# A change to a kernel

A Trainium2 kernel in Tile. Each change is traced through the code before it is run; then its result is given, and at the end why.

## The inputs

The reference program's inputs, by name, type and shape:

~~~text
x: float32 [8, 256, 512]
ctx_2048: float32 [8, 256, 512]
L0_xattn_Wq: float32 [512, 512]
L0_xattn_Wk: float32 [128, 512]
L0_xattn_Wv: float32 [128, 512]
L0_xattn_Wfc: float32 [512, 512]
L0_xattn_bfc: float32 [512]
L0_ffn_gate_w: float32 [32, 512]
L0_ffn_Wg: float32 [32, 512, 192]
L0_ffn_Wu: float32 [32, 512, 192]
L0_ffn_Wd: float32 [32, 192, 512]
L0_ffn_cWg: float32 [16, 512, 128]
L0_ffn_cWu: float32 [16, 512, 128]
L0_ffn_cWd: float32 [16, 128, 512]
~~~

## The kernel

This version passes the check below. Parts that the changes do not touch are left out, as marked.

~~~python
from functools import partial
from contextlib import ExitStack, nullcontext
import concourse.bass as bass
import concourse.tile as tile
from concourse import mybir
from concourse.ap import dram_disjoint_views
from concourse.masks import make_identity
from concourse._compat import with_exitstack
F32 = mybir.dt.float32
I32 = mybir.dt.int32
U32 = mybir.dt.uint32
AF = mybir.ActivationFunctionType
ALU = mybir.AluOpType
AX = mybir.AxisListType
P = 128
B, S, E = 8, 256, 512
HEADS, GROUPS, HD = 32, 8, 16
NT = B * S // P
KC = E // P
NE, NCH, TOPK = 32, 16, 4
SMALL_SCALE = 0.05
LN_EPS = 1e-5
AHEAD, AHEAD_OF = 2, B - 2
CAPS = [352] + [320] * 3 + [304] * 4 + [288] * 4 + [272] * 5 + [256] * 2 + [240] * 6
CAPS += [224] * 3 + [208, 192, 160, 128]
RANKS = [len(CAPS) - 1, len(CAPS) - 2] + list(range(len(CAPS) - 2))
SHARES = [CAPS[r] for r in RANKS]
NS = (max(CAPS) + P - 1) // P
HALF, QUARTER = P // 2, P // 4
DRAINS = (7, 15, 23)
WARM = 24
MAXT = B * S
NO_ONE = NS * P
class InOrder:
    def __init__(self, tc, engine):
        self.tc, self.engine, self.last = tc, engine, None
    def __getattr__(self, name):
        instruction = getattr(self.engine, name)
        def issue(*args, **kwargs):
            this = instruction(*args, **kwargs)
            if self.last is not None:
                self.tc.add_manual_dep(
                    this.ins, self.last.ins.name,
                    mybir.DependencyInfo(mybir.DependencyClass.NoSync, mybir.DependencyReason.SCHED_ONLY),
                    reason="its slot comes later",
                )
            self.last = this
            return this
        return issue
@with_exitstack
def xattn_moe(ctx: ExitStack, tc, x, ctxT, wqT, wkT, wvT, wfcT, bfc, gateT, wx, ws, out):
    nc = tc.nc
    pe, dve, act = (InOrder(tc, e) for e in (nc.tensor, nc.vector, nc.scalar))
    const = ctx.enter_context(tc.tile_pool(name="const", bufs=1))
    small = ctx.enter_context(tc.tile_pool(name="small", bufs=4))
    xn_all = nc.dram_tensor("xn_all", (B * S + NO_ONE, E), F32, kind="Internal").ap()
    lists = nc.dram_tensor("lists", (NE * MAXT, 2), F32, kind="Internal").ap()
    tbl_i = nc.dram_tensor("tbl_i", (P, 2), I32, kind="Internal").ap()
    tbl_f = nc.dram_tensor("tbl_f", (P, 1), F32, kind="Internal").ap()
    list_views = dram_disjoint_views(lists, NT * TOPK)
    ident = const.tile([P, P], F32, tag="ident", name="ident")
    make_identity(nc, ident)
    ones = const.tile([P, P], F32, tag="ones", name="ones")
    dve.memset(ones, 1.0)
    taken = const.tile([P, NE], F32, tag="taken", name="taken")
    dve.memset(taken, 0.0)
    block = const.tile([P, 2], F32, tag="block", name="block")
    free = const.tile([P, 2], F32, tag="free", name="free")
    ident_b = ident.rearrange("p (i r d) -> p i r d", r=2, d=HD)
    for r in range(2):
        dve.tensor_reduce(block[:, r : r + 1], ident_b[:, :, r, :], AX.XY, ALU.add)
        dve.tensor_reduce(free[:, r : r + 1], ident_b[:, :, 1 - r, 0], AX.X, ALU.add)
    mhalf = const.tile([P, 1], F32, tag="mhalf", name="mhalf")
    nc.gpsimd.memset(mhalf, -0.5)
    gate_sb = const.tile([P, KC, NE], F32, tag="gate", name="gate_sb")
    fills = []
    def counting(name, n, step, per_partition, base=0):
        i = const.tile([P, n], I32, tag=f"{name}_i", name=f"{name}_i")
        nc.gpsimd.iota(i, [[step, n]], base=base, channel_multiplier=per_partition)
        f = const.tile([P, n], F32, tag=f"{name}_f", name=f"{name}_f")
        fills.append(lambda: dve.tensor_copy(f, i))
        return i, f
    token_i = const.tile([P, NT], I32, tag="token", name="token_i")
    nc.gpsimd.iota(token_i, [[P, NT]], base=NO_ONE, channel_multiplier=1)
    _, part_f = counting("part", 1, 0, 1)
    _, col_f = counting("col", P, 1, 0)
    iota_e = col_f[:, :NE]
    _, base_f = counting("base", NE, MAXT, 0)
    _, edge_f = counting("edge", MAXT // P, P, 0)
    earlier = const.tile([P, P], F32, tag="earlier", name="earlier")
    fills.append(lambda: dve.tensor_scalar(earlier, col_f, part_f, None, ALU.is_gt))
    nothing = const.tile([P, E], F32, tag="nothing", name="nothing")
    ys = ctx.enter_context(tc.tile_pool(name="ys", bufs=1))
    ls = ctx.enter_context(tc.tile_pool(name="ls", bufs=6))
    no_one = const.tile([NE, NO_ONE, 2], F32, tag="no_one", name="no_one")
    caps = const.tile([P, NE], F32, tag="caps", name="caps")
    units = [
        [const.tile([P, NS * P], F32, tag=f"{n}{i}", name=f"{n}{i}") for n in "atb"]
        for i in range(2)
    ]
    def fill():
        for f in fills:
            f()
        for i in range(NE):
            if i == 0 or CAPS[i] != CAPS[i - 1]:
                nc.gpsimd.memset(caps[:, i:], float(CAPS[i]))
        for u in units[0] + units[1]:
            nc.gpsimd.memset(u, 0.0)
    def fill_blanks():
        dve.memset(nothing, 0.0)
        dve.memset(no_one, 0.0)
        nc.gpsimd.iota(
            no_one[:, :, 0].bitcast(I32), [[1, NO_ONE]], base=0, channel_multiplier=0
        )
    with ExitStack() as att:
        a6 = att.enter_context(tc.tile_pool(name="a6", bufs=6))
        aq = att.enter_context(tc.tile_pool(name="aq", bufs=3))
        a2 = att.enter_context(tc.tile_pool(name="a2", bufs=2))
        a1 = att.enter_context(tc.tile_pool(name="a1", bufs=1))
        a3 = att.enter_context(tc.tile_pool(name="a3", bufs=3))
        aw = att.enter_context(tc.tile_pool(name="aw", bufs=1))
        bw = att.enter_context(tc.tile_pool(name="bw", bufs=1))
        b3 = att.enter_context(tc.tile_pool(name="b3", bufs=3))
        b2 = att.enter_context(tc.tile_pool(name="b2", bufs=2))
        ax = att.enter_context(tc.tile_pool(name="ax", bufs=8))
        ps_s = att.enter_context(tc.tile_pool(name="ps_s", bufs=1, space=bass.MemoryType.PSUM))
        ps_t = att.enter_context(tc.tile_pool(name="ps_t", bufs=1, space=bass.MemoryType.PSUM))
        ps_m = att.enter_context(tc.tile_pool(name="ps_m", bufs=4, space=bass.MemoryType.PSUM))
        acc = {}
        def statistics(src, n):
            st = small.tile([P, 6], F32, tag="st", name=f"st{n}")
            latest["seen"] = dve.bn_stats(st, src)
            mv = small.tile([P, 2], F32, tag="mv", name=f"mv{n}")
            dve.bn_aggr(mv, st)
            ve = small.tile([P, 1], F32, tag="ve", name=f"ve{n}")
            dve.tensor_scalar(ve, mv[:, 1:2], LN_EPS, None, ALU.add)
            rstd = small.tile([P, 1], F32, tag="rstd", name=f"rstd{n}")
            latest["rstd"] = nc.gpsimd.tensor_tensor(rstd, ve, mhalf, ALU.pow)
            return mv, rstd
        def scaled(dst, src, of):
            mv, rstd = of
            latest["scaled"] = dve.tensor_scalar(
                dst, src, mv[:, 0:1], rstd, ALU.subtract, ALU.mult
            )
        later = []
        def hold(load):
            if passed:
                tc.add_manual_dep(
                    load.ins, passed[-1].ins.name,
                    mybir.DependencyInfo(mybir.DependencyClass.Sync, mybir.DependencyReason.DATA),
                    reason="earlier loads go first",
                )
        passed, latest = [], {}
        def load_x(b):
            for t in (2 * b, 2 * b + 1):
                acc[t] = ax.tile([P, E], F32, tag="acc", name=f"acc{t}")
                hold(nc.sync.dma_start(out=acc[t], in_=x[t * P : (t + 1) * P, :]))
        def load_ctx(b, queue=nc.sync):
            t = b3.tile([P, KC, S], F32, tag="ctx", name=f"ctx_{b}")
            latest["load"] = queue.dma_start(
                out=t, in_=ctxT[b].rearrange("p (kc n) -> p kc n", kc=KC)
            )
            return t
        wq_sb = bw.tile([P, KC, E], F32, tag="wq", name="wq_sb")
        wk_sb = bw.tile([P, KC, P], F32, tag="wk", name="wk_sb")
        wv_sb = bw.tile([P, KC, P], F32, tag="wv", name="wv_sb")
        wfc_sb = aw.tile([P, KC, E], F32, tag="wfc", name="wfc_sb")
        bfc_sb = aw.tile([P, E], F32, tag="bfc", name="bfc_sb")
        for t, queue in ((0, nc.sync), (1, nc.scalar)):
            acc[t] = ax.tile([P, E], F32, tag="acc", name=f"acc{t}")
# ... lines 171 to 174 left out
        with tc.issue_after(latest["load"].ins):
            act.activation(small.tile([P, 1], F32, tag="warm", name="warm"), ones[:, :1], AF.Exp)
        pm = ps_m.tile([P, KC, P], F32, tag="pm", name="pm_warm")
        for i in range(WARM):
            pe.transpose(pm[:, i % KC, :], ident, ident)
        mixers = [aw.tile([P, 2, GROUPS, 32], F32, tag=f"va{i}", name=f"va{i}") for i in range(3)]
        def clear_values():
            clear = nc.gpsimd.memset(mixers[0], 0.0)
            tc.add_manual_dep(
# ... lines 184 to 209 left out
        def norm(t):
            xns[t] = b2.tile([P, E], F32, tag=f"xn{t % 2}", name=f"xn_{t}")
            of = statistics(acc[t], f"a{t}")
            def scale():
                scaled(xns[t], acc[t], of)
                nc.gpsimd.tensor_tensor(acc[t], acc[t], bfc_sb, ALU.add)
            later.append(scale)
        def project(b):
            xT = b2.tile([P, KC, S], F32, tag="xT", name=f"xT_{b}")
            qT = [aq.tile([P, KC, S], F32, tag=f"qT{r}", name=f"qT_{b}_{r}") for r in range(2)]
            kT = a2.tile([P, 2, S], F32, tag="kT", name=f"kT_{b}")
            k1 = b3.tile([P, 2, S], F32, tag="k1", name=f"k1_{b}")
# ... lines 222 to 224 left out
            def turn_x(i):
                t = 2 * b + i
                pm = ps_m.tile([P, KC, P], F32, tag="pm", name=f"pmx_{t}")
                for c in range(KC):
                    pe.transpose(pm[:, c, :], xns[t][:, c * P : (c + 1) * P], ident)
                (dve.tensor_copy if t == 1 else act.copy)(xT[:, :, i * P : (i + 1) * P], pm)
            def keys():
                pm = ps_m.tile([P, S], F32, tag="pm", name=f"pmk_{b}")
# ... lines 233 to 240 left out
                def bare():
                    for r in range(2):
                        act.activation(kT[:, r, :], pm, AF.Copy, scale=block[:, r : r + 1])
                def with_ones():
                    act.activation(
                        k1[:, 0, :], pm, AF.Identity, scale=block[:, 0:1], bias=free[:, 0:1]
                    )
                    dve.tensor_scalar(
                        k1[:, 1, :], pm, block[:, 1:2], free[:, 1:2], ALU.mult, ALU.add
                    )
# ... lines 251 to 255 left out
            def values():
                pm = ps_m.tile([P, 2, P], F32, tag="pm", name=f"pmv_{b}")
                for i in range(2):
                    for kc in range(KC):
                        pe.matmul(
                            pm[:, i, :],
                            lhsT=c_sb[:, kc, i * P : (i + 1) * P],
                            rhs=wv_sb[:, kc, :],
                            start=(kc == 0),
                            stop=(kc == KC - 1),
                        )
                act.copy(v[:, :, :, :HD], pm.rearrange("p i (g d) -> p i g d", d=HD))
            def queries(c):
                pm = ps_m.tile([P, S], F32, tag="pm", name=f"pmq_{b}_{c}")
                for kc in range(KC):
                    pe.matmul(
                        pm,
                        lhsT=wq_sb[:, kc, c * P : (c + 1) * P],
                        rhs=xT[:, kc, :],
                        start=(kc == 0),
                        stop=(kc == KC - 1),
                    )
                for r in range(2):
                    act.activation(qT[r][:, c, :], pm, AF.Copy, scale=1.0 / HD**0.5)
# ... lines 280 to 285 left out
        def scores(k, i):
# ... lines 287 to 289 left out
            if i == 0:
                maxima[k] = a2.tile([P, 2, 2, 2, 4], F32, tag="mx", name=f"mx_{k}")
            home = ps_t if 8 * k + i < LAG and i % 2 else ps_s
            sc = home.tile([P, 2, 2, S], F32, tag="st" if home is ps_t else "sc", name=f"sc_{k}_{i}")
# ... lines 294 to 307 left out
        def shift(k):
# ... lines 309 to 311 left out
            pm = ps_m.tile([16, 2, P], F32, tag="pm", name=f"pmn_{k}")
# ... lines 313 to 316 left out
            mT = a2.tile([16, S], F32, tag="mT", name=f"mT_{k}")
# ... lines 318 to 325 left out
        def soft(k, i):
# ... lines 327 to 329 left out
            pT = a6.tile([P, 2, 2 * S], F32, tag="pT", name=f"pT_{k}_{i}")
            weights[k, r, kh, hf] = pT
            home = ps_s if 8 * k + i + LAG >= 16 * B and i % 2 else ps_t
            st = home.tile([P, 2, 2 * S], F32, tag="sc" if home is ps_s else "st", name=f"st_{k}_{i}")
# ... lines 334 to 344 left out
        def mix(k, r):
            b, c = divmod(k, 2)
            v = ready[b][3]
            po = ps_m.tile([P, 2 * S], F32, tag="pm", name=f"po_{k}_{r}")
# ... lines 349 to 357 left out
            turned = a2.tile([P, 2 * S // 32, 32], F32, tag="os", name=f"os_{k}_{r}")
            dve.transpose(turned.rearrange("p n g -> p (n g)"), po)
            def divide():
                if r == 0:
                    mixed[k] = a2.tile([P, 2 * S // 32, 2, HD], F32, tag="o", name=f"o_{k}")
                rr = small.tile([P, 2 * S // 32], F32, tag="rr", name=f"rr_{k}_{r}")
                dve.reciprocal(rr, turned[:, :, HD])
                dve.tensor_tensor(
                    mixed[k][:, :, r, :],
                    turned[:, :, :HD],
                    rr.unsqueeze(2).to_broadcast([P, 2 * S // 32, HD]),
                    ALU.mult,
                )
                if r:
                    later.append(back)
            def back():
                oT = a1.tile([P, 2, S], F32, tag=f"oT{c}", name=f"oT_{k}")
                dve.transpose(
                    oT.rearrange("p j q -> p (j q)"),
                    mixed.pop(k).rearrange("p n r d -> p (n r d)"),
                )
                mixed[b, "oT", c] = oT
            later.append(divide)
        def finish(t):
            box = {}
            tok = slice(t % 2 * P, t % 2 * P + P)
            def fc(h):
                half = slice(h * (E // 2), (h + 1) * (E // 2))
                pm = ps_m.tile([P, E // 2], F32, tag="pm", name=f"pmf_{t}_{h}")
# ... lines 387 to 397 left out
                row = box["row"] = a3.tile([P, E], F32, tag="row", name=f"row_{t}")
                def stats():
                    of = statistics(acc[t], f"f{t}")
                    act.dma_start(out=out[NO_ONE + t * P :][:P], in_=acc[t])
                    def scale():
                        scaled(row, acc[t], of)
                        later.append(
                            lambda: act.dma_start(out=xn_all[NO_ONE + t * P :][:P], in_=row)
                        )
                    later.append(scale)
                later.append(stats)
            def turn_h():
                pm = ps_m.tile([P, KC, P], F32, tag="pm", name=f"pmh_{t}")
                for c in range(KC):
                    pe.transpose(pm[:, c, :], box["row"][:, c * P : (c + 1) * P], ident)
                hT = a2.tile([P, KC, P], F32, tag="hT", name=f"hT_{t}")
                act.copy(hT, pm)
                box["hT"] = hT
            def route():
                pm = ps_m.tile([P, NE], F32, tag="pm", name=f"pmr_{t}")
# ... lines 418 to 425 left out
                lg = small.tile([P, NE], F32, tag="lg", name=f"lg_{t}")
                dve.tensor_copy(lg, pm)
                top = small.tile([P, 8], F32, tag="top", name=f"top_{t}")
                dve.max(top, lg)
                nmx = small.tile([P, 1], F32, tag="nmx", name=f"nmx_{t}")
                dve.tensor_scalar(nmx, top[:, 0:1], -1.0, None, ALU.mult)
                ex = small.tile([P, TOPK], F32, tag="ex", name=f"ex_{t}")
                wsum = small.tile([P, 1], F32, tag="wsum", name=f"wsum_{t}")
                hot = small.tile([P, TOPK, NE], F32, tag="hot", name=f"hot_{t}")
                sel = small.tile([P, NE], F32, tag="sel", name=f"sel_{t}")
                def select():
                    act.activation(ex, top[:, :TOPK], AF.Exp, bias=nmx, accum_out=wsum)
                    which = small.tile([P, 8], U32, tag="which", name=f"which_{t}")
                    dve.max_index(which, top, lg)
                    e4 = small.tile([P, TOPK], F32, tag="e4", name=f"e4_{t}")
                    dve.tensor_copy(e4, which[:, :TOPK])
                    dve.tensor_tensor(
                        hot,
                        e4.unsqueeze(2).to_broadcast([P, TOPK, NE]),
                        iota_e.unsqueeze(1).to_broadcast([P, TOPK, NE]),
                        ALU.is_equal,
                    )
                    dve.tensor_reduce(sel, hot.rearrange("p k e -> p e k"), AX.X, ALU.add)
                later.append(select)
                box.update(hot=hot, sel=sel, ex=ex, wsum=wsum)
            def place():
                hot, sel, ex = box["hot"], box["sel"], box["ex"]
                pm = ps_m.tile([P, NE], F32, tag="pm", name=f"pmp_{t}")
                pe.matmul(pm, lhsT=ones, rhs=taken, start=True, stop=False)
                pe.matmul(pm, lhsT=earlier, rhs=sel, start=False, stop=True)
                place = small.tile([P, NE], F32, tag="place", name=f"place_{t}")
                dve.tensor_tensor(place, pm, base_f, ALU.add)
                dve.tensor_tensor(taken, taken, sel, ALU.add)
                ent = small.tile([P, TOPK, 2], F32, tag="ent", name=f"ent_{t}")
# ... lines 460 to 462 left out
                rw = small.tile([P, 1], F32, tag="rw", name=f"rw_{t}")
# ... lines 464 to 468 left out
                slot = small.tile([P, TOPK], F32, tag="slot", name=f"slot_{t}")
                dve.tensor_reduce(slot, hot, AX.X, ALU.add)
                slot_i = small.tile([P, TOPK], I32, tag="slot_i", name=f"slot_i_{t}")
# ... lines 472 to 483 left out
        def ranked(name, took=None):
            pm = ps_m.tile([NE, 1], F32, tag="pm", name=f"pm_{name}")
# ... lines 486 to 488 left out
            pr = ps_m.tile([NE, NE], F32, tag="pm", name=f"pm_{name}s")
# ... lines 490 to 492 left out
            count = const.tile([NE, 1], F32, tag=name, name=name)
            dve.tensor_copy(count, pm)
            key = const.tile([NE, 1], F32, tag="key", name=f"key_{name}")
# ... lines 496 to 498 left out
            more = const.tile([NE, NE], F32, tag="more", name=f"more_{name}")
# ... lines 500 to 503 left out
            def rest():
                rank = const.tile([NE, 1], F32, tag="rank", name=f"rank_{name}")
                dve.tensor_reduce(rank, more, AX.X, ALU.add)
                at_rank = const.tile([NE, NE], F32, tag="at_rank", name=f"at_rank_{name}")
                dve.tensor_scalar(at_rank, iota_e[:NE], rank, None, ALU.is_equal)
                return count, rank, at_rank
            return rest
        first_ones = {}
        def count_ahead():
            first_ones["ranks"] = ranked("so_far")
        def rank_ahead():
            count, rank, at_rank = first_ones["ranks"]()
            done = const.tile([NE, 1], F32, tag="done", name="done_ahead")
            dve.tensor_scalar(done, rank, float(AHEAD), None, ALU.is_lt)
            dve.scalar_tensor_tensor(done, count, float(S), done, ALU.min, ALU.mult)
            took = const.tile([NE, NE], F32, tag="took", name="took")
            dve.tensor_scalar(took, ident[:NE, :NE], done, -1.0, ALU.mult, ALU.mult)
            first_ones.update(at_rank=at_rank, done=done, took=took)
        def choose_ahead():
            pm = ps_m.tile([1, NE], F32, tag="pm", name="pm_ahead")
            pe.matmul(pm, lhsT=part_f[:NE], rhs=first_ones["at_rank"], start=True, stop=True)
            order = const.tile([1, AHEAD], I32, tag="order_ahead", name="order_ahead")
            dve.tensor_copy(order, pm[:, :AHEAD])
            first_ones["order"] = order
        def fetch_ahead():
# ... lines 529 to 534 left out
            for n, e in enumerate(experts):
                li = const.tile([P, S // P, 2], F32, tag=f"li_ahead{n}", name=f"li_ahead{n}")
# ... lines 537 to 541 left out
            for n, e in enumerate(experts):
                def load(tile, source, lo, hi):
                    nc.sync.dma_start(
                        out=tile[:, : hi - lo],
                        in_=source[bass.ds(e, 1), :, lo:hi].rearrange("o p n -> (o p) n"),
                    )
                    return tile
                def flat(pool, tag, size, of):
                    return pool.tile([P, size], F32, tag=tag, name=f"{of}_ahead{n}")
# ... lines 551 to 574 left out
        def gather_ahead():
            for n in range(AHEAD):
                rows = [b2.tile([P, E], F32, tag=f"xn{j}", name=f"ahead{n}_{j}") for j in range(2)]
# ... lines 578 to 587 left out
        def ahead(n):
# ... lines 589 to 592 left out
            xT = [ax.tile([P, half, S], F32, tag="acc", name=f"xT_ahead{n}_0")]
            xT.append(
                nothing.rearrange("p (c n) -> p c n", c=half) if n
                else ax.tile([P, half, S], F32, tag="acc", name=f"xT_ahead{n}_1")
# ... lines 597 to 599 left out
            def turn(kc):
                pm = ps_m.tile([P, S], F32, tag="pm", name=f"pmt_ahead{n}_{kc}")
                for j in range(2):
                    pe.transpose(
                        pm[:, j * P : (j + 1) * P], rows[j][:, kc * P : (kc + 1) * P], ident
                    )
                dst = xT[kc // half][:, kc % half, :]
                if n or kc % 2:
                    act.copy(dst, pm)
                else:
                    dve.tensor_copy(dst, pm)
            def sum_of(name):
                if n:
                    return ps_m.tile([P, S], F32, tag="pm", name=f"pm_ahead{n}_{name}")
                if name in ("g", "us"):
                    pool, tag = (ps_s, "sc") if name == "g" else (ps_t, "st")
                    sums["home"] = pool.tile([P, 4, S], F32, tag=tag, name=f"home_{name}")
                return sums["home"][:, {"g": 0, "u": 1, "ug": 2, "gs": 3, "us": 0}[name], :]
            def product(name, cols):
                sums[name] = sum_of(name)
                for kc in range(KC):
                    pe.matmul(
                        sums[name], lhsT=cols[kc], rhs=xT[kc // half][:, kc % half, :],
                        start=(kc == 0), stop=(kc == KC - 1),
                    )
            def gated():
                sg = b3.tile([P, 2, S], F32, tag="k1", name=f"sg_ahead{n}")
                act.activation(sg[:, 0, :], sums["g"], AF.Silu)
                dve.tensor_tensor(a[:, :S], sg[:, 0, :], sums["u"], ALU.mult)
                steps["sg"] = sg
            def gated_tail():
                st = steps["sg"][:HALF, 1, :]
                act.activation(st, sums["ug"][HALF:], AF.Silu)
                for j in range(2):
                    tok = slice(j * P, (j + 1) * P)
                    dve.tensor_tensor(
                        at[j * HALF : (j + 1) * HALF, tok], st[:, tok], sums["ug"][:HALF, tok],
                        ALU.mult,
                    )
            def gated_small():
                ss = steps["sg"][:, 0, :]
                act.activation(ss, sums["gs"], AF.Silu)
                dve.scalar_tensor_tensor(
                    b[:, :S], ss, SMALL_SCALE, sums["us"], ALU.mult, ALU.mult
                )
            def second():
                toks = [slice(j * P, (j + 1) * P) for j in range(2)]
                py = [ps_m.tile([P, E], F32, tag="pm", name=f"py_ahead{n}_{j}") for j in range(2)]
# ... lines 648 to 655 left out
                for j in range(2):
                    y = ys.tile([P, E], F32, tag=f"y{n}{j}", name=f"y_ahead{n}_{j}")
# ... lines 658 to 670 left out
        LAG = 10
# ... lines 672 to 716 left out
        def put_off():
            now = later[:]
            later.clear()
            for step in now:
                step()
# ... lines 722 to 737 left out
        def run(s, what):
# ... lines 739 to 747 left out
            elif kind == "tile":
                norm(int(rest[0]))
            elif kind == "this":
                projects[b][rest[0]]()
            elif kind == "next":
                if b + 1 < B:
                    if b + 1 not in projects:
                        projects[b + 1] = project(b + 1)
                    projects[b + 1][rest[0]]()
            else:
                b -= {"done": 1, "late": 2}[kind]
                if 0 <= b < B:
                    t = 2 * b + int(rest[0])
                    if t not in finishes:
                        finishes[t] = finish(t)
                    finishes[t][rest[1]]()
        for s in range(16 * B + LAG + 1):
            k, i = divmod(s, 8)
            if s == 16 * B + LAG:
# ... lines 767 to 769 left out
                early[0]["us"]()
            if i == 0 and 0 < k <= 2 * B:
                shift(k - 1)
            if k < 2 * B:
# ... lines 774 to 778 left out
            for what in special.get(s, slots[slot]):
                if not (b == B and what.startswith("done")):
                    run(s, what)
            if s in idle:
                pm = ps_m.tile([P, KC, P], F32, tag="pm", name=f"idle_{s}")
                for c in range(idle[s]):
                    pe.transpose(pm[:, c % KC, :], ident, ident)
            if s == 18:
                fill_blanks()
                hold(nc.sync.dma_start(
                    out=lists.rearrange("(e n) c -> e n c", e=NE)[:, :NO_ONE, :], in_=no_one
                ))
                hold(nc.sync.dma_start(
                    out=lists.rearrange("(e n) c -> e n c", e=NE)[:, NO_ONE : NO_ONE + S, :],
                    in_=no_one[:, :S, :],
                ))
                hold(nc.sync.dma_start(
                    out=xn_all[:NO_ONE, :].rearrange("(j p) r -> p j r", p=P),
                    in_=nothing.unsqueeze(1).to_broadcast([P, NS, E]),
                ))
            if s in do_ahead:
                with tc.issue_after(latest["moved"].ins), tc.issue_after(latest["rstd"].ins):
                    do_ahead[s]()
            if slot == 4 and b + 2 < B:
                load_x(b + 2)
                ctxs[b + 2] = load_ctx(b + 2)
                hold(latest["load"])
        last = [finish(t) for t in (NT - 2, NT - 1)]
        def ending(i, name):
            last[i][name]()
            put_off()
            put_off()
# ... lines 811 to 826 left out
        for step in early[1]["turn"][2:]:
            step()
        assert not later
        count, _, at_rank = ranked("count", first_ones["took"])()
        pm = ps_m.tile([1, NE], F32, tag="pm", name="pm_order")
        pe.matmul(pm, lhsT=part_f[:NE], rhs=at_rank, start=True, stop=True)
        pr = ps_m.tile([1, NE], F32, tag="pm", name="pm_begin")
        pe.matmul(pr, lhsT=first_ones["done"], rhs=at_rank, start=True, stop=True)
        order = const.tile([1, NE], I32, tag="order", name="order")
        dve.tensor_copy(order, pm)
        begin_f = const.tile([1, NE], F32, tag="begin_f", name="begin_f")
        dve.tensor_copy(begin_f, pr)
        dve.scalar_tensor_tensor(begin_f, pm, float(MAXT), begin_f, ALU.mult, ALU.add)
        begin = const.tile([1, NE], I32, tag="begin", name="begin")
# ... lines 841 to 854 left out
    wts = ctx.enter_context(tc.tile_pool(name="wts", bufs=4, reuse_waits="tile"))
    m1 = ctx.enter_context(tc.tile_pool(name="m1", bufs=1, reuse_waits="tile"))
    m2 = ctx.enter_context(tc.tile_pool(name="m2", bufs=2, reuse_waits="tile"))
    m3 = ctx.enter_context(tc.tile_pool(name="m3", bufs=3, reuse_waits="tile"))
    m6 = ctx.enter_context(tc.tile_pool(name="m6", bufs=6, reuse_waits="tile"))
    ps_x = ctx.enter_context(tc.tile_pool(name="ps_x", bufs=2, reuse_waits="tile", space=bass.MemoryType.PSUM))
    ps_u = ctx.enter_context(tc.tile_pool(name="ps_u", bufs=3, reuse_waits="tile", space=bass.MemoryType.PSUM))
    ps_y = ctx.enter_context(tc.tile_pool(name="ps_y", bufs=3, reuse_waits="tile", space=bass.MemoryType.PSUM))
    def large_of(e_r, n):
        wm = wts.tile([P, 5 * E], F32, tag="wm", name=f"wm_{n}")
        load = nc.sync.dma_start(out=wm, in_=wx[bass.ds(e_r, 1), :, :].rearrange("o p n -> (o p) n"))
        if n == 1:
            tc.add_manual_dep(
                load.ins, gathers[1].ins.name,
                mybir.DependencyInfo(mybir.DependencyClass.Sync, mybir.DependencyReason.DATA),
                reason="the rows go first",
            )
        return wm
    def small_of(e_r, n):
        sm = wts.tile([P, 3 * E], F32, tag="sm", name=f"sm_{n}")
        loads.append(nc.sync.dma_start(out=sm, in_=ws[bass.ds(e_r, 1), :, :].rearrange("o p n -> (o p) n")))
        return sm
    def weights_of(e_r, n):
        return large_of(e_r, n), small_of(e_r, n)
    def list_of(entries, n, ns, few=False):
        li = ls.tile([P, NS + 1, 2], F32, tag="li", name=f"li_{n}")
        held["lists", n] = nc.sync.dma_start(
            out=li[:, :ns, :], in_=entries.rearrange("(j p) c -> p j c", p=P)
        )
        if few:
            nc.sync.dma_start(out=li[HALF:, NS, :], in_=entries[(ns - 1) * P :][:HALF])
        return li
    gathers = {}
    def tokens_of(li, n, ns):
        rows = m3.tile([P, NS, E], F32, tag="rows", name=f"rows_{n}")
        for j in range(ns):
            gathers[n] = nc.gpsimd.indirect_dma_start(
                out=rows[:, j, :],
                out_offset=None,
                in_=xn_all,
                in_offset=bass.IndirectOffsetOnAxis(ap=li[:, j, 0:1].bitcast(I32), axis=0),
            )
        return rows
    def tiles_of(w):
        sizes = [min(P, w - i) for i in range(0, w, P)]
        lots = [
            "" if m > HALF or len(sizes) == 1 else "few" if m > QUARTER else "very few"
            for m in sizes
        ]
        full = lots.count("")
        for j in range(full - full % 2):
            lots[j] = "second" if j % 2 else "first"
        return list(zip(sizes, lots))
    def turned(n, rows, ns):
        xT = m2.tile([P, KC, NS * P], F32, tag="xT", name=f"exT_{n}")
        def chunk(kc):
            pt = ps_x.tile([P, NS * P], F32, tag="pt", name=f"ept_{n}_{kc}")
            for j in range(ns):
                tensor.transpose(
                    pt[:, j * P : (j + 1) * P], rows[:, j, kc * P : (kc + 1) * P], ident
                )
            if kc % 2:
                nc.scalar.copy(xT[:, kc, : ns * P], pt[:, : ns * P])
            else:
                nc.vector.tensor_copy(xT[:, kc, : ns * P], pt[:, : ns * P])
        return xT, chunk
    def inner(n, xT, wm, sm, acts, w, between=lambda kc: None):
        a, at, b = acts
        up = wm[:, : 3 * E].rearrange("p (kc n) -> p kc n", kc=KC)
        us = sm[:, : 2 * E].rearrange("p (kc n) -> p kc n", kc=KC)
        def product(cols, name):
            pu = ps_u.tile([P, NS * P], F32, tag="pu", name=f"pu_{n}_{name}")
            for kc in range(KC):
                tensor.matmul(
                    pu[:, :w], lhsT=cols(kc), rhs=xT[:, kc, :w],
                    start=(kc == 0), stop=(kc == KC - 1),
                )
            return pu
        g = product(lambda kc: up[:, kc, 0:P], "g")
        sg = m3.tile([P, NS * P], F32, tag="sg", name=f"sg_{n}")
        nc.scalar.activation(sg[:, :w], g[:, :w], AF.Silu)
        between(0)
        u = product(lambda kc: up[:, kc, P : 2 * P], "u")
        nc.vector.tensor_tensor(a[:, :w], sg[:, :w], u[:, :w], ALU.mult)
        between(1)
        ug = product(lambda kc: up[:, kc, 2 * P : 3 * P], "ug")
        st = m3.tile([HALF, NS * P], F32, tag="st", name=f"st_{n}")
        nc.scalar.activation(st[:, :w], ug[HALF:, :w], AF.Silu)
        for j, (m, lot) in enumerate(tiles_of(w)):
            tok = slice(j * P, j * P + m)
            half = slice(HALF, P) if lot == "second" else slice(0, HALF)
            nc.vector.tensor_tensor(at[half, tok], st[:, tok], ug[:HALF, tok], ALU.mult)
        between(2)
        g = product(lambda kc: us[:, kc, 0:P], "gs")
        sg = m3.tile([P, NS * P], F32, tag="sg", name=f"ss_{n}")
        nc.scalar.activation(sg[:, :w], g[:, :w], AF.Silu)
        between(3)
        u = product(lambda kc: us[:, kc, P : 2 * P], "us")
        nc.vector.scalar_tensor_tensor(
            b[:, :w], sg[:, :w], SMALL_SCALE, u[:, :w], ALU.mult, ALU.mult
        )
    def down(n, acts, wm, sm, li, weight, w):
        a, at, b = acts
        wa, wt, wb = wm[:, 3 * E : 4 * E], wm[:, 4 * E :], sm[:, 2 * E :]
        stores = []
        py = {}
        tiles = tiles_of(w)
        def evict(j):
            m, lot = tiles[j]
            y = m6.tile([P, E], F32, tag="y", name=f"y_{n}_{j}")
            if lot == "few":
                y2 = m2.tile([HALF, E], F32, tag="y2", name=f"y2_{n}_{j}")
# ... lines 967 to 972 left out
            elif lot == "very few":
                y2 = m2.tile([QUARTER, E], F32, tag="y2", name=f"y2_{n}_{j}")
# ... lines 975 to 993 left out
        for j, (m, lot) in enumerate(tiles):
            tok = slice(j * P, (j + 1) * P)
            py[j] = ps_y.tile([P, E], F32, tag="py", name=f"py_{n}_{j}")
# ... lines 997 to 1030 left out
    def beyond():
        ps = m1.tile([NE, NE], F32, tag="tmp", name="tmp")
        nc.vector.tensor_tensor(ps, at_rank, caps[:NE], ALU.mult)
        has = m1.tile([NE, 4], F32, tag="has", name="has")
# ... lines 1035 to 1039 left out
        over = m1.tile([NE, 1], F32, tag="over", name="over")
        nc.vector.tensor_tensor(over, has[:, 1:2], has[:, 2:3], ALU.subtract)
        steps = MAXT // P
        edge = m1.tile([NE, steps], F32, tag="edge", name="edge")
        nc.vector.tensor_scalar(edge, edge_f[:NE], over, None, ALU.is_lt)
        extra = m1.tile([NE, 1], F32, tag="extra", name="extra")
        nc.vector.tensor_reduce(extra, edge, AX.X, ALU.add)
        pm = ps_x.tile([NE, 1], F32, tag="pt", name="pm_first")
        nc.tensor.matmul(pm, lhsT=earlier[:NE, :NE], rhs=extra, start=True, stop=True)
        nc.vector.tensor_copy(has[:, 3:4], pm)
        ends_at = m1.tile([NE, 1], F32, tag="ends_at", name="ends_at")
        nc.vector.tensor_tensor(ends_at, has[:, 3:4], extra, ALU.add)
        pm = ps_x.tile([P, 1], F32, tag="pt", name="pm_total")
        nc.tensor.matmul(pm, lhsT=ones[:NE], rhs=extra, start=True, stop=True)
        total = m1.tile([P, 1], I32, tag="total", name="total")
        nc.vector.tensor_copy(total, pm)
        whose = m1.tile([NE, P], F32, tag="whose", name="whose")
# ... lines 1057 to 1060 left out
        pm = ps_x.tile([P, 4], F32, tag="pt", name="pm_whose")
        nc.tensor.matmul(pm, lhsT=whose, rhs=has, start=True, stop=True)
        of = m1.tile([P, 4], F32, tag="of", name="of")
        nc.vector.tensor_copy(of, pm)
        lo = m1.tile([P, 2], F32, tag="lo", name="lo")
# ... lines 1066 to 1069 left out
        nc.vector.scalar_tensor_tensor(
            lo[:, 1:2], of[:, 1:2], float(P), lo[:, 0:1], ALU.subtract, ALU.min
        )
        ended = m1.tile([P, 1], F32, tag="ended", name="ended")
        nc.vector.tensor_tensor(ended, lo[:, 0:1], lo[:, 1:2], ALU.subtract)
        pair_i = m1.tile([P, 2], I32, tag="pair_i", name="pair_i")
# ... lines 1076 to 1079 left out
        nc.vector.tensor_copy(pair_i[:, 1:2], lo[:, 1:2])
        nc.sync.dma_start(out=tbl_f, in_=ended)
        nc.sync.dma_start(out=tbl_i, in_=pair_i)
        line = m1.tile([1, P, 2], I32, tag="line", name="line")
        nc.sync.dma_start(out=line, in_=tbl_i.rearrange("(o n) c -> o n c", o=1))
        return total, line
    ns_of = [(c + P - 1) // P for c in SHARES]
    held = {}
    loads = []
    def numbers(i):
        with tc.issue_after(loads[-1].ins) if i > 3 else nullcontext():
            held["expert", i] = nc.sync.value_load(
                order[0:1, RANKS[i] : RANKS[i] + 1], min_val=0, max_val=NE - 1
            )
            held["row", i] = nc.sync.value_load(
                begin[0:1, RANKS[i] : RANKS[i] + 1], min_val=0, max_val=NE * MAXT - NS * P
            )
    def fetch_list(i):
        if i < NE:
            if i > 3:
                numbers(i)
            held["list", i] = list_of(
                lists[bass.ds(held["row", i], ns_of[i] * P), :], i, ns_of[i],
                tiles_of(SHARES[i])[-1][1] == "few",
            )
    def fetch_weights(i):
        if i < NE:
            held["weights", i] = weights_of(held["expert", i], i)
    def fetch_tokens(i):
        if i < NE:
            held["tokens", i] = tokens_of(held["list", i], i, ns_of[i])
    before = []
    def in_turn(stores):
        for j, s in enumerate(stores):
            for t in stores[:j]:
                tc.declare_no_dep(s.ins, t.ins, reason="different tokens")
            for t in before:
                tc.add_manual_dep(
                    s.ins, t.ins.name,
                    mybir.DependencyInfo(mybir.DependencyClass.Sync, mybir.DependencyReason.DATA),
                    reason="the same tokens",
                )
        before[:] = stores
    def behind(instruction):
        return tc.issue_after(instruction.ins)
    def add_ahead(n):
        in_turn([
            nc.gpsimd.indirect_dma_start(
                out=out,
                out_offset=bass.IndirectOffsetOnAxis(
                    ap=first_ones["li", n][:, j, 0:1].bitcast(I32), axis=0
                ),
                in_=y,
                in_offset=None,
                compute_op=ALU.add,
            )
            for j, y in enumerate(first_ones["y", n])
        ])
    for i in range(4):
# ... lines 1139 to 1141 left out
    fetch_tokens(0)
    with behind(held["lists", 3]):
        fetch_weights(0)
    fetch_tokens(1)
    fetch_weights(1)
    fetch_weights(2)
    tensor = pe
    now = turned(0, held["tokens", 0], ns_of[0])
    for kc in range(KC):
        now[1](kc)
    with behind(gathers[1]):
        fetch_tokens(2)
    with behind(gathers[2]):
        add_ahead(0)
    with behind(before[-1]):
        fetch_tokens(3)
    with behind(gathers[3]):
        add_ahead(1)
    for i in range(NE):
        if i > 0:
            fetch_tokens(i + 3)
        fetch_weights(i + 3)
        fetch_list(i + 4)
        wm, sm = held["weights", i]
        acts = units[i % 2]
        tensor = nc.tensor if i else pe
        if i + 1 < NE:
            then = turned(i + 1, held["tokens", i + 1], ns_of[i + 1])
            inner(i, now[0], wm, sm, acts, SHARES[i], then[1])
        else:
            inner(i, now[0], wm, sm, acts, SHARES[i])
        now = then
        li = held["list", i]
        with behind(gathers[min(i + 3, NE - 1)]):
            stores = down(i, acts, wm, sm, li, lambda j: li[:, j, 1:2], SHARES[i])
        in_turn(stores)
        if i in DRAINS:
            with behind(stores[-1]):
                nc.gpsimd.drain()
        if i == 2:
            total, line = beyond()
    n_extra = nc.values_load(total[0:1, 0:1], min_val=0, max_val=TOPK * NT)
    with tc.For_i(0, n_extra, 1) as i:
        at = line.rearrange("o n c -> o (n c)")
        e_r = nc.sync.value_load(at[:, bass.ds(i * 2, 1)], min_val=0, max_val=NE - 1)
        row_r = nc.sync.value_load(
            at[:, bass.ds(i * 2 + 1, 1)], min_val=0, max_val=NE * MAXT - P
        )
        li = list_of(lists[bass.ds(row_r, P), :], "l", 1)
        wm, sm = weights_of(e_r, "l")
        rows = tokens_of(li, "l", 1)
        ed = m1.tile([P, 1], F32, tag="led", name="led")
        nc.sync.dma_start(out=ed, in_=tbl_f[bass.ds(i, 1), :].to_broadcast([P, 1]))
        weight = m1.tile([P, 1], F32, tag="weight", name="weight")
        nc.vector.scalar_tensor_tensor(
            weight, part_f, ed, li[:, 0, 1:2], ALU.is_ge, ALU.mult
        )
        xT, chunk = turned("l", rows, 1)
        for kc in range(KC):
            chunk(kc)
        inner("l", xT, wm, sm, units[0], P)
        last = down("l", units[0], wm, sm, li, lambda j: weight, P)
        for t in before:
            tc.add_manual_dep(
                last[0].ins, t.ins.name,
                mybir.DependencyInfo(mybir.DependencyClass.Sync, mybir.DependencyReason.DATA),
                reason="the same tokens",
            )
def kernel(**inputs):
    import numpy as np
    import concourse.bacc as bacc
    from concourse.bass_utils import run_bass_kernel_spmd
    def turned(a):
        return np.ascontiguousarray(np.asarray(a).T)
    def heads(a, *order):
        a = a.reshape(E, 4, 2, 2, 2, HD)
        return np.ascontiguousarray(a.transpose(order).reshape(E, E))
    def rows_first(a):
        n, _, w = a.shape
        return a.reshape(n, KC, P, w).transpose(0, 2, 1, 3)
    def chunks(a):
        flat = rows_first(a.reshape(-1, E, a.shape[-1]))
        return np.ascontiguousarray(flat.reshape(*a.shape[:-2], P, -1))
    def first_layer(*blocks):
        return rows_first(np.concatenate(blocks, axis=2)).reshape(NE, P, -1)
# ... lines 1227 to 1231 left out
    given = {
        "x": np.ascontiguousarray(np.asarray(inputs["x"]).reshape(B * S, E)),
        "ctxT": chunks(np.asarray(inputs["ctx_2048"]).transpose(0, 2, 1)),
        "wqT": chunks(
            heads(turned(inputs["L0_xattn_Wq"]), 0, 3, 4, 1, 2, 5)
            .reshape(E, 2, E // 2).transpose(1, 0, 2)
        ),
        "wkT": chunks(turned(inputs["L0_xattn_Wk"])),
        "wvT": chunks(turned(inputs["L0_xattn_Wv"])),
        "wfcT": chunks(turned(heads(np.asarray(inputs["L0_xattn_Wfc"]), 0, 3, 4, 1, 2, 5))),
        "bfc": np.ascontiguousarray(inputs["L0_xattn_bfc"]),
        "gateT": chunks(turned(inputs["L0_ffn_gate_w"])),
        "wx": np.ascontiguousarray(
            np.concatenate([large, d[:, :P], np.tile(d[:, P:], (1, 2, 1))], axis=2)
# ... lines 1246 to 1250 left out
    for name, a in given.items():
        arrays[f"in_{name}_dram"] = a
        args.append(
            nc.dram_tensor(
# ... lines 1255 to 1257 left out
    args.append(nc.dram_tensor("out_dram", (B * S + NO_ONE, E), F32, kind="ExternalOutput").ap())
# ... lines 1259 to 1263 left out
~~~

## The check

Each version is built for the chip and then run in the instruction-level simulator with its race detector on. The run must end, and the outputs must be finite and agree with the reference within bounds. A version can fail by a data race, a semaphore race, a deadlock, NaN or inf, wrong values, a read of memory that it has not written, or a refusal by the build. The simulator fills memory that was never written with NaN and refuses most reads of bytes that still belong to an earlier tile. Tile gives a tile its slot at its first write; tiles of one tag take their slots in the order in which the code first writes them, while other ready work may be reordered; a deadlock over slots is found when the kernel is built.

## Change 1, to the kernel above

~~~diff
--- before.py
+++ after.py
@@ -9,6 +9,7 @@
 F32 = mybir.dt.float32
 I32 = mybir.dt.int32
 U32 = mybir.dt.uint32
+U16 = mybir.dt.uint16
 AF = mybir.ActivationFunctionType
 ALU = mybir.AluOpType
 AX = mybir.AxisListType
@@ -27,10 +28,13 @@
 SHARES = [CAPS[r] for r in RANKS]
 NS = (max(CAPS) + P - 1) // P
 HALF, QUARTER = P // 2, P // 4
+FIRST_TURNED = 6
 DRAINS = (7, 15, 23)
 WARM = 24
 MAXT = B * S
 NO_ONE = NS * P
+def halves_of(a):
+    return a.bitcast(U16).rearrange("p (n two) -> p two n", two=2)
 class InOrder:
     def __init__(self, tc, engine):
         self.tc, self.engine, self.last = tc, engine, None
@@ -54,6 +58,7 @@
     const = ctx.enter_context(tc.tile_pool(name="const", bufs=1))
     small = ctx.enter_context(tc.tile_pool(name="small", bufs=4))
     xn_all = nc.dram_tensor("xn_all", (B * S + NO_ONE, E), F32, kind="Internal").ap()
+    xn_split = nc.dram_tensor("xn_split", (B * S + NO_ONE, 2 * E), U16, kind="Internal").ap()
     lists = nc.dram_tensor("lists", (NE * MAXT, 2), F32, kind="Internal").ap()
     tbl_i = nc.dram_tensor("tbl_i", (P, 2), I32, kind="Internal").ap()
     tbl_f = nc.dram_tensor("tbl_f", (P, 1), F32, kind="Internal").ap()
@@ -92,6 +97,8 @@
     nothing = const.tile([P, E], F32, tag="nothing", name="nothing")
     ys = ctx.enter_context(tc.tile_pool(name="ys", bufs=1))
     ls = ctx.enter_context(tc.tile_pool(name="ls", bufs=6))
+    a3 = ctx.enter_context(tc.tile_pool(name="a3", bufs=3))
+    last_splits = []
     no_one = const.tile([NE, NO_ONE, 2], F32, tag="no_one", name="no_one")
     caps = const.tile([P, NE], F32, tag="caps", name="caps")
     units = [
@@ -117,7 +124,6 @@
         aq = att.enter_context(tc.tile_pool(name="aq", bufs=3))
         a2 = att.enter_context(tc.tile_pool(name="a2", bufs=2))
         a1 = att.enter_context(tc.tile_pool(name="a1", bufs=1))
-        a3 = att.enter_context(tc.tile_pool(name="a3", bufs=3))
         aw = att.enter_context(tc.tile_pool(name="aw", bufs=1))
         bw = att.enter_context(tc.tile_pool(name="bw", bufs=1))
         b3 = att.enter_context(tc.tile_pool(name="b3", bufs=3))
@@ -401,9 +407,22 @@
                     act.dma_start(out=out[NO_ONE + t * P :][:P], in_=acc[t])
                     def scale():
                         scaled(row, acc[t], of)
-                        later.append(
-                            lambda: act.dma_start(out=xn_all[NO_ONE + t * P :][:P], in_=row)
-                        )
+                        def split(engine):
+                            rows = xn_split[NO_ONE + t * P :][:P]
+                            engine.dma_start(out=rows[:, :E], in_=row[:, : E // 2].bitcast(U16))
+                            halves = a3.tile([P, E], U16, tag="split", name=f"split_{t}")
+                            engine.copy(
+                                halves.rearrange("p (two n) -> p two n", two=2),
+                                halves_of(row[:, E // 2 :]),
+                            )
+                            engine.dma_start(out=rows[:, E:], in_=halves)
+                        def store():
+                            act.dma_start(out=xn_all[NO_ONE + t * P :][:P], in_=row)
+                            if t < NT - 3:
+                                later.append(partial(split, act))
+                            else:
+                                last_splits.append(partial(split, nc.scalar))
+                        later.append(store)
                     later.append(scale)
                 later.append(stats)
             def turn_h():
@@ -796,6 +815,10 @@
                     out=xn_all[:NO_ONE, :].rearrange("(j p) r -> p j r", p=P),
                     in_=nothing.unsqueeze(1).to_broadcast([P, NS, E]),
                 ))
+                hold(nc.sync.dma_start(
+                    out=xn_split[:NO_ONE, :].rearrange("(j p) r -> p j r", p=P),
+                    in_=nothing.bitcast(U16).unsqueeze(1).to_broadcast([P, NS, 2 * E]),
+                ))
             if s in do_ahead:
                 with tc.issue_after(latest["moved"].ins), tc.issue_after(latest["rstd"].ins):
                     do_ahead[s]()
@@ -886,12 +909,16 @@
         return li
     gathers = {}
     def tokens_of(li, n, ns):
+        split = n != "l" and n >= FIRST_TURNED
         rows = m3.tile([P, NS, E], F32, tag="rows", name=f"rows_{n}")
+        if split:
+            rows = rows.rearrange("p j n -> p (j n)").bitcast(U16)
+            rows = rows.rearrange("p (j n) -> p j n", j=NS)
         for j in range(ns):
             gathers[n] = nc.gpsimd.indirect_dma_start(
                 out=rows[:, j, :],
                 out_offset=None,
-                in_=xn_all,
+                in_=xn_split if split else xn_all,
                 in_offset=bass.IndirectOffsetOnAxis(ap=li[:, j, 0:1].bitcast(I32), axis=0),
             )
         return rows
@@ -905,18 +932,30 @@
         for j in range(full - full % 2):
             lots[j] = "second" if j % 2 else "first"
         return list(zip(sizes, lots))
-    def turned(n, rows, ns):
+    def turn_halves(rows, n, w):
+        halves = m2.tile([P, KC, NS * P], U16, tag="halves", name=f"halves_{n}")
+        for j, (m, _) in enumerate(tiles_of(w)):
+            held["turned", n] = nc.sync.dma_start(
+                out=halves[:, :, j * P : j * P + m], in_=rows[:m, j, E:], transpose=True
+            )
+        return halves
+    def turned(n, rows, ns, w, halves=None):
         xT = m2.tile([P, KC, NS * P], F32, tag="xT", name=f"exT_{n}")
         def chunk(kc):
+            copy = nc.scalar.copy if kc % 2 else nc.vector.tensor_copy
+            if kc >= KC // 2 and halves is not None:
+                copy(
+                    halves_of(xT[:, kc, :w]),
+                    halves.rearrange("p (two c) n -> p c two n", two=2)[:, kc - KC // 2, :, :w],
+                )
+                return
             pt = ps_x.tile([P, NS * P], F32, tag="pt", name=f"ept_{n}_{kc}")
             for j in range(ns):
+                part = rows[:, j, :] if halves is None else rows[:, j, :E].bitcast(F32)
                 tensor.transpose(
-                    pt[:, j * P : (j + 1) * P], rows[:, j, kc * P : (kc + 1) * P], ident
-                )
-            if kc % 2:
-                nc.scalar.copy(xT[:, kc, : ns * P], pt[:, : ns * P])
-            else:
-                nc.vector.tensor_copy(xT[:, kc, : ns * P], pt[:, : ns * P])
+                    pt[:, j * P : (j + 1) * P], part[:, kc * P : (kc + 1) * P], ident
+                )
+            copy(xT[:, kc, : ns * P], pt[:, : ns * P])
         return xT, chunk
     def inner(n, xT, wm, sm, acts, w, between=lambda kc: None):
         a, at, b = acts
@@ -1108,6 +1147,10 @@
     def fetch_tokens(i):
         if i < NE:
             held["tokens", i] = tokens_of(held["list", i], i, ns_of[i])
+    def turn_tokens(i):
+        if FIRST_TURNED <= i < NE:
+            with behind(held["lists", min(i + 2, NE - 1)]):
+                held["halves", i] = turn_halves(held["tokens", i], i, SHARES[i])
     before = []
     def in_turn(stores):
         for j, s in enumerate(stores):
@@ -1146,7 +1189,7 @@
     fetch_weights(1)
     fetch_weights(2)
     tensor = pe
-    now = turned(0, held["tokens", 0], ns_of[0])
+    now = turned(0, held["tokens", 0], ns_of[0], SHARES[0])
     for kc in range(KC):
         now[1](kc)
     with behind(gathers[1]):
@@ -1160,16 +1203,23 @@
     for i in range(NE):
         if i > 0:
             fetch_tokens(i + 3)
-        fetch_weights(i + 3)
         fetch_list(i + 4)
+        turn_tokens(i + 2)
+        with behind(held["turned", i + 2]) if FIRST_TURNED <= i + 2 < NE - 1 else nullcontext():
+            fetch_weights(i + 3)
         wm, sm = held["weights", i]
         acts = units[i % 2]
         tensor = nc.tensor if i else pe
         if i + 1 < NE:
-            then = turned(i + 1, held["tokens", i + 1], ns_of[i + 1])
+            then = turned(
+                i + 1, held["tokens", i + 1], ns_of[i + 1], SHARES[i + 1],
+                held.get(("halves", i + 1)),
+            )
             inner(i, now[0], wm, sm, acts, SHARES[i], then[1])
         else:
             inner(i, now[0], wm, sm, acts, SHARES[i])
+        if last_splits and i:
+            last_splits.pop(0)()
         now = then
         li = held["list", i]
         with behind(gathers[min(i + 3, NE - 1)]):
@@ -1196,7 +1246,7 @@
         nc.vector.scalar_tensor_tensor(
             weight, part_f, ed, li[:, 0, 1:2], ALU.is_ge, ALU.mult
         )
-        xT, chunk = turned("l", rows, 1)
+        xT, chunk = turned("l", rows, 1, P)
         for kc in range(KC):
             chunk(kc)
         inner("l", xT, wm, sm, units[0], P)
~~~

### Trace

1. The diff, in order.
- New names: U16, FIRST_TURNED = 6, and `halves_of` (a float row viewed as `p two n`).
- New DRAM tensor `xn_split`, (2048+384) rows of 1024 u16.
- Pool `a3` moves to the outer context; list `last_splits` is added.
- After the normed row is ready, `store` writes `xn_all`. `split` writes `xn_split` through a new `a3` tile "split" [128,512] u16. It runs through `later` for t < NT-3, otherwise it goes into `last_splits`.
- The blank rows of `xn_split` are filled at s == 18.
- `tokens_of` gathers from `xn_split` for n >= 6.
- `turn_halves` issues DMA transposes into `m2` tag "halves"; `turned` copies halves into `xT` for kc 2 and 3.
- The main loop gains `turn_tokens(i + 2)`, moves `fetch_weights` behind it, and pops one deferred split per trip under `if last_splits and i`.

2. Row format. The store `rows[:, :E]` takes 256 floats as 512 u16. Then `halves` is laid out as 256 low words followed by 256 high words, stored at `rows[:, E:]`. Both DMAs have matching shapes, [128,512] u16, and no cast. Even if the ScalarE copy of u16 passes through fp32, as the Trainium skill describes that engine's compute, every 16-bit integer is exact there. The little-endian word order is undone by the same `halves_of` view on the reading side, so the format agrees with itself.

3. Does the transpose meet its operand rules? The Trainium skill's DMA page asks for HWDGE, an SBUF destination, 2-byte elements, partitions in multiples of 16 and 32-byte alignment. `nc.sync` issues it and the dtype is u16. The remainders of the caps modulo 128 are 96, 64, 48, 32, 16, 0, 112, 96, 80, 64, 32, 0, so m is always a multiple of 16. The destination offset j*256 bytes and source offset j*2048+1024 bytes are both aligned. That page states 2-byte bf16/fp16; u16 has the same width. All transposes are on one queue, so its two-stream corruption warning does not apply here.

4. Does each transposed column land at the right place? Input [m,512] becomes [512,m], held as [P,4,m]. Chunks 0 and 1 are low words; chunks 2 and 3 are high words. `"p (two c) n -> p c two n"` at kc-2 gives [P,2,w], and `halves_of(xT[:, kc, :w])` is also [P,2,w]. Only :w is written, and `product` reads only `xT[:, kc, :w]`. These shapes and bytes agree.

5. Space and slots. "halves" costs 4*384*2 = 3072 bytes, 6144 for two slots. `a3` stays open with 3*2048 + 3*1024 = 9216 bytes. The attention phase grows by the split tiles only; the total cannot be formed with `fetch_ahead` and others partly left out. For slots, at i = 4 halves_6 is first written, at i = 5 halves_7, at i = 6 halves_8. halves_6 was last read by chunks in trip 5, before halves_8 in code order. No circular wait shows.

6. Keys in the loop. At i = 4, `fetch_list(8)` runs, then `turn_tokens(6)` uses `held["lists", 8]`, which exists. `behind(held["turned", 6])` exists after it. At i = 28, list 31 already exists and `min(i + 2, NE - 1)` selects 31 for index 30; at i = 29, index 31 clamps to 31. At i = 29 the condition 31 < 31 is false and `fetch_weights(32)` does nothing. Names are defined before use.

7. Who writes `xn_split` before the first read? Blank rows come from the s == 18 store. NT = 2048/128 = 16, so NT-3 = 13. Tiles 0 to 12 have `split` placed in `later`, and `assert not later` shows that all of those ran. Tiles 13, 14 and 15 go to `last_splits`, three entries.

8. The pops by trip, with the gather that each trip emits first:
- i = 0: no `fetch_tokens` in the loop (0 to 3 were fetched before); `last_splits and i` is false, nothing is popped.
- i = 1: `fetch_tokens(4)` reads `xn_all`; the first entry is popped.
- i = 2: `fetch_tokens(5)` reads `xn_all`; the second is popped.
- i = 3: `fetch_tokens(6)` is the first with `n >= FIRST_TURNED`, so it gathers from `xn_split`; the third entry is popped only after `inner(3, ...)`.

9. Can another edge put the third split before gather 6? Tile derives dependencies from accesses in traced order. When gather 6 is traced, the third tile's rows have no writer, so there is no read-after-write edge. When the split is traced later, it is a write to a tensor with an earlier reader, so it is made to wait for the gather. The wrong order is therefore fixed rather than left to timing, which makes it something other than a race. `with behind(gathers[min(i + 3, NE - 1)])` concerns the output adds only.

10. Are the unwritten rows really asked for? The last entry is one token tile of 128 rows, tile 15 where the endings append in order t = 14 then 15. Each token enters 4 of 32 lists, so about 16 of its tokens fall to an average expert. SHARES[6] is CAPS[4] = 304, a popular expert's rank, and its list runs in token order up to 304 entries. With counts near the caps, the list reaches tile 15. `ranked` and `place` are partly left out, so the exact entries are not visible, but a busy expert with no token there is very unlikely.

11. What does the read meet? `xn_split` is Internal DRAM and these 128 rows have no other writer: the blank fill covers only `[:NO_ONE]`. The gather takes never-written bytes into rows_6. Its first half is then viewed as F32 and transposed by TensorE. The root and first event is the unwritten read in gather 6. By gather 7, at i = 4, all rows have been written.

12. Remaining place: the tail loop calls `tokens_of(li, "l", 1)`, where `n != "l"` is false first, so no string comparison occurs and `xn_all` is used. It closes.

13. Weighing. Format, transpose rules, slots and keys hold in the printed lines. The pop schedule, trips 1, 2, 3 against a first split gather in trip 3 ahead of its pop, leaves one token tile of `xn_split` unwritten when it is read, on every schedule. The forecast is a read of never-written memory; NaN seen downstream is the same fault's later face.

Verdict before the run: it reads memory that it has not written, or goes out of bounds (chance of passing: 5 in 100).

### Result

The version read memory that it had not written, or went out of bounds.

~~~text
RuntimeError: Attempt to read data for DRAM tensor xn_split accessed memory that's uninitialized
~~~

## Trying a fix

Steps 8 to 11 found it: the uninitialized part of `xn_split` is the third deferred split, popped in trip 3 after gather 6. The first split gather must follow all three pops; `FIRST_TURNED = 7` moves it to trip 4 and keeps the guard on trip 0.

~~~diff
--- before.py
+++ after.py
@@ -29,5 +29,5 @@
 NS = (max(CAPS) + P - 1) // P
 HALF, QUARTER = P // 2, P // 4
-FIRST_TURNED = 6
+FIRST_TURNED = 7
 DRAINS = (7, 15, 23)
 WARM = 24
~~~

Pops in trips 1, 2 and 3 now all precede gather 7, traced in trip 4, so Tile gives it read-after-write edges on every split. Expert 6 uses `xn_all` with the old transposes. `turn_tokens(7)` in trip 5 finds `held["lists", 9]`. No space is added. The remaining risk is a race or wrong values behind the DMA transposes, which the stopped run may not have reached. Chance of passing: 87 in 100.

The patched version passed the check.

The run confirms that with `FIRST_TURNED = 7` the check reaches its end with right values, DMA transposes included; the patched version was not run on a chip. The patch cures the fault. It gives up the split gather and DMA transpose for position 6, which "Expert 6" means: the position in the loop, since `order` picks the expert. Dropping `and i` would instead put the pops in trips 0, 1 and 2, untested here.

## Why change 1 failed

In Tile, dependencies follow the access history in traced order, so a read waits only for writes already traced. Before the change, every store of a token tile to `xn_all` went through `later`, and `assert not later` stood ahead of `fetch_tokens(0)`. `last_splits` lies outside that assertion.

A chip would be harmed too, because by the code the rows would hold whatever that DRAM held before; not run.

The trace in hindsight. Steps 8 and 9 decided it, and the recount of the pops agrees. Step 10's order of tiles 14 and 15 rests on endings partly left out, and its claim that a busy list reaches the missing tile is an estimate. Step 10 is also wrong to stop that list at 304 entries: gather 6 takes `ns_of[6]` = 3 blocks of 128, which is 384 entries. The message settles that unwritten bytes of `xn_split` were read, but not which rows. The patched version's pass leaves the row format, u16 transposes and slots without objection from the checker, and proves nothing about the chip.

To carry over. When stores are deferred, find where each store that a read needs is traced and check that it comes before that read, within one loop trip too (here both fell in trip 3), since Tile orders a read only after writes already traced.
